# A change to a kernel

A Trainium2 kernel in Tile. Each change is traced through the code before it is run; then its result is given, and at the end why.

## The inputs

From the reference program:

~~~python
kernel_name = 'mk_conv_preact_d4_conv_nchw128_3db239'
~~~

The reference program's inputs, by name, type and shape:

~~~text
x: float32 [4, 128, 128, 128]
L0_conv_offset_w: float32 [27, 128, 3, 3]
L0_conv_offset_b: float32 [27]
L0_conv_weight: float32 [128, 128, 3, 3]
L1_conv_w3: float32 [16, 128, 5, 7]
L1_conv_w4: float32 [16, 16]
L1_conv_w5: float32 [128, 16]
L2_conv_pre_w: float32 [128]
L2_conv_pre_b: float32 [128]
L2_conv_post_w: float32 [128]
L2_conv_post_b: float32 [128]
L2_conv_dw_w: float32 [64, 1, 3, 3]
L2_conv_in_proj_w: float32 [256, 64]
L2_conv_conv_w: float32 [128, 1, 3, 3]
L2_conv_conv_b: float32 [128]
L2_conv_x_proj_w: float32 [4, 36, 128]
L2_conv_dt_w: float32 [4, 128, 4]
L2_conv_dt_b: float32 [4, 128]
L2_conv_A_logs: float32 [512, 16]
L2_conv_Ds: float32 [512]
L2_conv_out_norm_w: float32 [128]
L2_conv_out_norm_b: float32 [128]
L2_conv_out_proj_w: float32 [64, 128]
L3_conv_W: float32 [128, 128, 3, 3]
L3_conv_b: float32 [128]
~~~

## The kernel

This version passes the check below. Parts that the changes do not touch are left out, as marked.

~~~python
from contextlib import ExitStack
import numpy as np
import concourse.bass as bass
import concourse.tile as tile
from concourse import mybir
from concourse.masks import make_identity
from concourse._compat import with_exitstack
F32 = mybir.dt.float32
I32 = mybir.dt.int32
U32 = mybir.dt.uint32
AF = mybir.ActivationFunctionType
ALU = mybir.AluOpType
PSUM = bass.MemoryType.PSUM
DRAM = bass.MemoryType.DRAM
P = 128
H = 128
W = 128
HW = H * W
R = 4
N = R * W
NBLK = H // R
KK = 9
NST = 16
NDIR = 4
DTR = 4
HALF = P // 2
Q = 32
NG = 4
GN_EPS = 1e-5
PRE_EPS = 1e-6
OUT_EPS = 1e-5
MAX_OFF = max(H, W) / 4.0
THETA = 0.7
TW = W + 1
ROWS = 16
BPS = ROWS // R
SB = 8
BPB = SB // R
LOG_EXP = "natural_log_exp_and_others"
V_PREW, V_PREB, V_POSTW, V_POSTB, V_CONVB, V_ONW, V_ONB, V_B3 = range(8)
V_DTB = 8
V_DS = 12
NVEC = 16
def taps():
    order = [4] + [t for t in range(9) if t != 4]
    return [(t, t // 3 - 1, t % 3 - 1) for t in order]
def span(shift, n):
    lo, hi = max(0, -shift), n - max(0, shift)
    return slice(lo, hi), slice(lo + shift, hi + shift)
def row_span(y0, shift, top, rows=R):
    lo, hi = max(0, -(y0 + shift)), min(rows, H - (y0 + shift))
    if lo >= hi:
        return None
    return slice(lo, hi), slice(y0 + lo + shift - top, y0 + hi + shift - top)
def keep_order(tc, started):
    last = {}
    for ins in tc.nc.cur_bb.bb.instructions[started:]:
        before = last.get(ins.engine)
        if before is not None:
            tc.add_manual_dep(
                ins,
                before,
                mybir.DependencyInfo(mybir.DependencyClass.NoSync, mybir.DependencyReason.DATA),
                reason="in order",
            )
        last[ins.engine] = ins.name
MORE = None
def weave(n, order, ready=lambda t: True):
    total = n + max(step[0] for group in order for step in group if step is not MORE)
    for t in range(total):
# ... lines 71 to 78 left out
                    more = step[1](t - step[0])
                    left = left if more is None else more
            yield (t + (k + 1) / len(order)) / total
        for _ in left:
            pass
@with_exitstack
def conv_preact_kernel(ctx: ExitStack, tc: tile.TileContext, a: dict, nb: int):
    nc = tc.nc
    x_in, out = a["x"], a["out"]
    const = ctx.enter_context(tc.tile_pool(name="const", bufs=1))
    small = ctx.enter_context(tc.tile_pool(name="small", bufs=2))
    dram = ctx.enter_context(tc.tile_pool(name="dram", bufs=2, space=DRAM))
    hp = ctx.enter_context(tc.tile_pool(name="sch", bufs=4))
    bp = ctx.enter_context(tc.tile_pool(name="scb", bufs=2))
    sp = ctx.enter_context(tc.tile_pool(name="scp", bufs=2))
    pss = ctx.enter_context(tc.tile_pool(name="scps", bufs=1, space=PSUM))
    psb = ctx.enter_context(tc.tile_pool(name="bgps", bufs=1, space=PSUM))
    def load(pool, src, shape, name, **kw):
        t = pool.tile(shape, F32, name=name, **kw)
        nc.sync.dma_start(t, src)
        return t
    def bank(which, name):
        return psb.tile([P, N], F32, name=name, tag=f"bank{which}")
    waiting = []
    def store(dst, src, after=3, of=None):
        waiting.append([after, of, dst, src])
    def stored(of):
        return all(w[1] is not of for w in waiting)
    def tick():
        for w in waiting:
            w[0] -= 1
        while waiting and waiting[0][0] <= 0:
            nc.sync.dma_start(*waiting.pop(0)[2:])
    def flush():
        while waiting:
            nc.sync.dma_start(*waiting.pop(0)[2:])
    ident = const.tile([P, P], F32, name="ident")
    make_identity(nc, ident)
    started = len(tc.nc.cur_bb.bb.instructions)
    nc.scalar.preload_act_table_set(LOG_EXP)
    gmat = load(const, a["gmat"], [P, P], "gmat_sb")
    jmat = load(const, a["jmat"], [P, P], "jmat_sb")
    cmat = load(const, a["cmat"], [P, P], "cmat_sb")
    gather = load(const, a["gather"], [P, NG, P], "gather_sb")
    xbc = load(const, a["xbc"], [P, NDIR, P], "xbc_sb")
    vec = load(const, a["vec"], [P, NVEC], "vec_sb")
    def col(i):
        return vec[:, i : i + 1]
    def eps_col(value, name):
        t = const.tile([P, 1], F32, name=name)
        nc.vector.memset(t, value)
        return t
    gn_eps = eps_col(GN_EPS, "gn_eps")
    pre_eps = eps_col(PRE_EPS, "pre_eps")
    out_eps = eps_col(OUT_EPS, "out_eps")
    minus = eps_col(-1.0, "minus")
    zero = const.tile([P, 2 * P], F32, name="zero")
    nc.vector.memset(zero, 0.0)
    xdt = load(const, a["xdt"], [DTR, NDIR, P], "xdt_sb")
    dtt = load(const, a["dtt"], [DTR, NDIR, P], "dtt_sb")
    wd = const.tile([P, NDIR, P], F32, name="wd")
    for k in range(NDIR):
        pw = bank(0, "pwd")
        nc.tensor.matmul(pw[:, 0:P], xdt[:, k, :], dtt[:, k, :], start=True, stop=True)
        nc.scalar.copy(wd[:, k, :], pw[:, 0:P])
    neg_a = load(const, a["alog"], [P, NDIR, NST], "neg_a")
    nc.scalar.activation(neg_a, neg_a, AF.Exp)
    nc.vector.tensor_scalar_mul(neg_a, neg_a, -1.0)
    ds = const.tile([P, 1], F32, name="ds")
    nc.vector.reduce_sum(ds, vec[:, V_DS : V_DS + NDIR], axis=mybir.AxisListType.X)
    def blk(t, i):
        return t[:, i * N : (i + 1) * N]
    def rows_of(t, y, n):
        return t[:, y * W : (y + n) * W].rearrange("p (r w) -> p r w", w=W)
    def flat(t):
        return t.rearrange("p r w -> p (r w)")
    def rsqrt(dst, src, eps):
        nc.scalar.activation(dst, src, AF.Ln, bias=eps)
        nc.scalar.activation(dst, dst, AF.Exp, scale=-0.5)
    def gn_affine(stats):
        mv = small.tile([P, 2], F32, name="mv")
        nc.vector.bn_aggr(mv, stats)
        pm = bank(0, "pm")[:, 0:1]
        nc.tensor.matmul(pm, gmat, mv[:, 0:1], start=True, stop=True)
        d = small.tile([P, 1], F32, name="gnd")
        nc.vector.tensor_sub(d, mv[:, 0:1], pm)
        e = small.tile([P, 1], F32, name="gne")
        nc.vector.scalar_tensor_tensor(e, d, d, mv[:, 1:2], ALU.mult, ALU.add)
        pv = bank(1, "pv")[:, 0:1]
        nc.tensor.matmul(pv, gmat, e, start=True, stop=True)
        sc = small.tile([P, 1], F32, name="gnscale")
        rsqrt(sc, pv, gn_eps)
        sh = small.tile([P, 1], F32, name="gnshift")
        nc.vector.scalar_tensor_tensor(sh, pm, -1.0, sc, ALU.mult, ALU.mult)
        return sc, sh
    def new_stats(b, layer):
        return small.tile([P, NBLK, 6], F32, name=f"stats_{b}_{layer}", tag="stats", bufs=3)
    def image(name, parts=P):
        return dram.tile([parts, HW], F32, name=name)
    def layer0_table(st):
        xb = x_in[st["b"]].rearrange("c h w -> c (h w)")
        stats = new_stats(st["b"], 0)
        table = dram.tile([TW * TW, 4 * P], F32, name="table")
        tv = table.rearrange("(y x) (q c) -> y x q c", x=TW, q=4)
        xnd = image("xnd")
        with ExitStack() as s:
            lp = s.enter_context(tc.tile_pool(name="l0l", bufs=2))
            got = {}
            def fetch(j):
                got[j] = load(lp, xb[:, 2 * j * N : 2 * (j + 1) * N], [P, 2 * N], "xst", bufs=3)
            def measure(j):
                for i in range(2):
                    nc.vector.bn_stats(stats[:, 2 * j + i, :], blk(got[j], i))
            for f in weave(NBLK // 2, [[(0, fetch)], [(2, measure)]]):
                yield 0.25 * f
            sc, sh = gn_affine(stats)
            for y, q in ((0, 0), (H, 2)):
                dst = tv[y, :, q : q + 2, :].rearrange("x q c -> x (q c)")
                nc.sync.dma_start(dst[0:W], zero[0:W])
                nc.sync.dma_start(dst[W : W + 1], zero[0:1])
            for x, q, y in ((0, 0, 1), (W, 1, 1), (0, 2, 0), (W, 3, 0)):
                nc.sync.dma_start(tv[y : y + H, x, q, :], zero[:, 0:P])
            yield 0.25
            def fetch_block(i):
                got["x", i] = load(lp, blk(xb, i), [P, N], "xt", bufs=4)
            def normalise(i):
                got["n", i] = xn = lp.tile([P, N], F32, name="xn", bufs=3)
                nc.scalar.activation(xn, got["x", i], AF.Identity, bias=sh, scale=sc)
                store(blk(xnd, i), xn)
            def turn(i):
                got["t", i] = pt = bank(i % 2, "pt")
                for r in range(R):
                    nc.tensor.transpose(
                        pt[:, r * P : (r + 1) * P], got["n", i][:, r * W : (r + 1) * W], ident
                    )
            def put(i):
                y = i * R
                gt = lp.tile([P, R, P], F32, name="gt", bufs=4)
                nc.scalar.copy(gt, got["t", i])
                for q in range(4):
                    ty, tx = y + 1 - q // 2, 1 - q % 2
                    store(
                        tv[ty : ty + R, tx : tx + W, q, :].rearrange("y x c -> x y c"), gt
                    )
            for f in weave(NBLK, [[(4, put)], [(0, fetch_block), (2, normalise)], [(3, turn)]]):
                yield 0.25 + 0.75 * f
            flush()
        st["table"], st["xn"] = table, xnd
    def layer0(st):
# ... lines 228 to 230 left out
        with ExitStack() as s:
            wp = s.enter_context(tc.tile_pool(name="l0w", bufs=1))
            ow = load(wp, a["ow"], [P, KK, Q], "ow_sb")
            ob = load(wp, a["ob"].partition_broadcast(P), [P, Q], "ob_sb")
            w0 = load(wp, a["w0"], [P, KK, P], "w0_sb")
            xbase = load(wp, a["xbase"], [P, KK], "xbase_sb")
            gp = s.enter_context(tc.tile_pool(name="l0g", bufs=4))
            pp = s.enter_context(tc.tile_pool(name="l0p", bufs=2))
            mp = s.enter_context(tc.tile_pool(name="l0m", bufs=1))
            def floor_weights(pos, tag):
                shape = [P, ROWS * KK]
                whole = mp.tile(shape, I32, name=f"whole{tag}")
                nc.vector.tensor_copy(whole, pos)
                low = mp.tile(shape, F32, name=f"low{tag}")
                nc.vector.tensor_copy(low, whole)
                over = mp.tile(shape, F32, name=f"over{tag}")
# ... lines 247 to 249 left out
                frac = mp.tile(shape, F32, name=f"frac{tag}")
                nc.vector.tensor_sub(frac, pos, low)
                held = mp.tile(shape, F32, name=f"held{tag}")
# ... lines 253 to 259 left out
            def fetch_strip(j):
                y0 = j * ROWS
                top, end = max(0, y0 - 1), min(H, y0 + ROWS + 1)
                xs = pp.tile([P, ROWS + 2, W], F32, name="xs", bufs=1)
                nc.sync.dma_start(xs[:, 0 : end - top, :], rows_of(xnd, top, end - top))
                ybase = pp.tile([P, ROWS, KK], F32, name="ybase")
                nc.sync.dma_start(ybase, a["ybase"][y0 : y0 + ROWS].partition_broadcast(P))
                got["s", j] = xs, ybase, top
            def positions(j):
                y0 = j * ROWS
                xs, ybase, top = got["s", j]
                po = bank(3, "po")
                po3 = po.rearrange("p (r w) -> p r w", w=W)
                jobs = [[] for _ in range(BPS)]
# ... lines 274 to 285 left out
                pos_c = mp.tile([P, N], F32, name="pos_c")
                nc.scalar.copy(pos_c, po)
                yield
                pt = bank(3, "ptp")
                for r in range(R):
                    nc.tensor.transpose(pt[:, r * P : (r + 1) * P], pos_c[:, r * W : (r + 1) * W], ident)
                yield
                off = mp.tile([P, ROWS, Q], F32, name="off")
# ... lines 294 to 299 left out
                mask = mp.tile([P, ROWS, KK], F32, name="mask")
# ... lines 301 to 303 left out
                for axis in range(2):
                    pos = mp.tile([P, ROWS, KK], F32, name=f"pos{axis}")
# ... lines 306 to 320 left out
                idx = pp.tile([P, ROWS * KK], U32, name="idx")
                nc.vector.tensor_scalar(idx, hy, float(TW + 1), None, ALU.add)
                yield
                wt = pp.tile([P, 4, ROWS * KK], F32, name="wt")
# ... lines 325 to 327 left out
            def where(n):
                i, k = divmod(n, KK)
                return i, k, i // BPS, i % BPS
            def gather(n):
                i, k, j, q = where(n)
                if k == 0:
                    got["x", i] = load(pp, blk(xb, i), [P, N], "xres", bufs=3)
                idx = got["i", j][1]
                got["g", n] = g = gp.tile([P, R, 4, P], F32, name="g")
# ... lines 337 to 344 left out
            def weigh_low(c):
                def one(n):
                    i, k, j, q = where(n)
                    wv, g = got["i", j][0], got["g", n]
                    if c == 0:
                        got["w", n] = pw = bank(2, "pw0")
                    for r in range(R):
                        nc.scalar.activation(
                            pw[:, r * P : (r + 1) * P] if c == 0 else g[:, r, c, :],
                            g[:, r, c, :], AF.Copy, scale=wv[:, r, q, k, c : c + 1],
                        )
                return one
            def weigh(n):
                i, k, j, q = where(n)
                wv, g = got["i", j][0], got.pop(("g", n))
                pw = got.pop(("w", n)).rearrange("p (r c) -> p r c", r=R)
                for c in (1, 2):
                    nc.vector.tensor_add(pw, pw, g[:, :, c, :])
                got["v", n] = v = gp.tile([P, R, P], F32, name="v", bufs=2)
                for r in range(R):
                    nc.vector.scalar_tensor_tensor(
                        v[:, r, :], g[:, r, 3, :], wv[:, r, q, k, 3:4], pw[:, r, :], ALU.mult, ALU.add
                    )
            def turn(n):
                v = got.pop(("v", n))
                got["t", n] = pst = bank(1, "pst")
                for r in range(R):
                    nc.tensor.transpose(pst[:, r * P : (r + 1) * P], v[:, r, :], ident)
            def copy(n):
                got["c", n] = smp = pp.tile([P, N], F32, name="smp")
                nc.scalar.copy(smp, got.pop(("t", n)))
            def project(n):
                i, k, j, q = where(n)
                if k == 0:
                    got["a", i] = bank(0, "acc")
                nc.tensor.matmul(got["a", i], w0[:, k, :], got.pop(("c", n)), start=k == 0, stop=k == KK - 1)
            def add(n):
                i, k, j, q = where(n)
                if k < KK - 1:
                    return
                x1 = pp.tile([P, N], F32, name="x1")
                nc.vector.tensor_add(x1, got.pop(("a", i)), got.pop(("x", i)))
                nc.vector.bn_stats(stats_out[:, i, :], x1)
                store(blk(keep, i), x1)
            per, strips = BPS * KK, H // ROWS
            ahead = {}
            def look(n):
                j, m = divmod(n, per)
                if m == 0 and j + 1 < strips:
                    fetch_strip(j + 1)
                    ahead[j + 1] = positions(j + 1)
                if m > 1:
                    next(ahead.get(j + 1, iter(())), None)
                if m == per - 1:
                    for _ in ahead.get(j + 1, ()):
                        pass
# ... lines 401 to 410 left out
    def layer1(st):
        M = 7 * 16
        x1d, stats = st["x1"], st["stats1"]
        keep, stats_out = image("x2d"), new_stats(st["b"], 2)
        with ExitStack() as s:
            wp = s.enter_context(tc.tile_pool(name="l1w", bufs=1))
            pp = s.enter_context(tc.tile_pool(name="l1p", bufs=2))
# ... lines 418 to 422 left out
            w54 = wp.tile([M, P], F32, name="w54")
            nc.scalar.copy(w54, pw[0:M, 0:P])
            moved = []
            for n in range(2):
                t = wp.tile([M, SB, W], F32, name=f"moved{n}")
# ... lines 428 to 431 left out
            def strip(i):
                y0 = i // BPB * SB
                return max(0, y0 - 4), min(H, y0 + SB + 4)
            def fetch(i):
                if i % BPB == 0:
                    top, end = strip(i)
                    got["x", i // BPB] = xr = pp.tile([P, SB + 8, W], F32, name="xr")
                    nc.sync.dma_start(xr[:, 0 : end - top, :], rows_of(x1d, top, end - top))
            def normalise(i):
                j = i // BPB
                top, end = strip(i)
                if i % BPB == 0:
                    got["n", j] = pp.tile([P, SB + 8, W], F32, name="xn1", bufs=3)
                half = (end - top + 1) // 2
                o = slice(0, half) if i % BPB == 0 else slice(half, end - top)
                for y in range(o.start, o.stop, R):
                    sl = slice(y, min(y + R, o.stop))
                    nc.scalar.activation(
                        got["n", j][:, sl, :], got["x", j][:, sl, :], AF.Identity, bias=sh, scale=sc
                    )
            def rows_in(i):
                xn, top = got["n", i // BPB], strip(i)[0]
                got["p", i] = p1 = bank(i % 2 * 2, "p1")[0:M].rearrange("p (r w) -> p r w", w=W)
                use = [(ky, row_span(i * R, 2 * ky - 4, top)) for ky in (2, 0, 1, 3, 4)]
                use = [x for x in use if x[1] is not None]
                for n, (ky, (o, f)) in enumerate(use):
                    nc.tensor.matmul(
                        p1[:, o, :], w3[:, ky, :], xn[:, f, :], start=n == 0, stop=n == len(use) - 1
                    )
                    yield
            def copy(i):
                j, q = divmod(i, BPB)
                if q == 0:
                    got["t", j] = pp.tile([M, SB, W], F32, name="t")
                nc.scalar.copy(got["t", j][:, q * R : (q + 1) * R, :], got.pop(("p", i)))
            def move(i):
                j, q = divmod(i, BPB)
                if q == BPB - 1:
                    for kx in range(7):
                        o, f = span(3 * kx - 9, W)
                        part = slice(kx * 16, (kx + 1) * 16)
                        store(moved[j % 2][part, :, o], got["t", j][part, :, f])
            def fetch_block(i):
                got["r", i] = load(pp, blk(x1d, i), [P, N], "xr1", bufs=4)
            def columns_in(i):
                j, q = divmod(i, BPB)
                got["q", i] = p2 = bank(1, "p2")
                nc.tensor.matmul(
                    p2, w54, flat(moved[j % 2][:, q * R : (q + 1) * R, :]), start=True, stop=True
                )
            def add(i):
                x2 = pp.tile([P, N], F32, name="x2")
                nc.vector.tensor_add(x2, got.pop(("q", i)), got.pop(("r", i)))
                nc.vector.bn_stats(stats_out[:, i, :], x2)
                store(blk(keep, i), x2)
            order = [[(0, fetch), (5, copy)], [(4, rows_in), MORE], [MORE], [(9, add)], [MORE],
                     [(2, normalise), MORE], [MORE], [(8, columns_in)], [(5, move), (6, fetch_block)]]
            yield from weave(NBLK, order)
            flush()
        st["x2"], st["stats2"] = keep, stats_out
    def layer2_pre(st):
        CH = 32
        x2d, stats = st["x2"], st["stats2"]
        zd, yd = image("zd"), image("yd", HALF)
        urow, ucol = image("urow"), image("ucol")
        st["z"], st["y1"], st["u"], st["out"] = zd, yd, (urow, ucol), 0
        low = slice(0, HALF)
        with ExitStack() as s:
            wp = s.enter_context(tc.tile_pool(name="l2w", bufs=1))
            pp = s.enter_context(tc.tile_pool(name="l2p", bufs=2))
            inx = load(wp, a["inx"], [P, P], "inx_sb")
            inz = load(wp, a["inz"], [P, P], "inz_sb")
            eye2 = load(wp, a["eye2"], [P, HALF], "eye2_sb")
            convw = wp.tile([P, 6, P], F32, name="convw_sb")
            for h in range(2):
                nc.sync.dma_start(convw[h * HALF : (h + 1) * HALF], a["convw"][h].partition_broadcast(HALF))
            dww = load(wp, a["dww"], [P, 6], "dww_sb")
            yield 0.0
            diag = wp.tile([P, 6, HALF], F32, name="diag")
# ... lines 511 to 515 left out
            cms = wp.tile([P, P], F32, name="cms")
            nc.vector.tensor_scalar_mul(cms, cmat, sc)
            pb = bank(0, "pb0")[:, 0:1]
            nc.tensor.matmul(pb, cmat, sh, start=True, stop=True)
            shc = wp.tile([P, 1], F32, name="shc")
            nc.scalar.copy(shc, pb)
            yield 0.0
            got = {}
            def fetch(i):
                got["x", i] = load(pp, blk(x2d, i), [P, N], "xr2", bufs=3)
            def centre(i):
                got["d", i] = pd = bank(2, "pd2")
                nc.tensor.matmul(pd, cms, got.pop(("x", i)), start=True, stop=True)
            def square(i):
                pd = got.pop(("d", i))
                got["d", i] = d = pp.tile([P, N], F32, name="d2", bufs=3)
                nc.scalar.activation(d, pd, AF.Identity, bias=shc)
                got["s", i] = sq = pp.tile([P, N], F32, name="sq2", bufs=3)
                nc.scalar.activation(sq, pd, AF.Square, bias=shc)
            def spread_variance(i):
                got["v", i] = pv = bank(3, "pv2")
                nc.tensor.matmul(pv, jmat, got["s", i], start=True, stop=True)
            def invert(i):
                rsqrt(got["s", i], got.pop(("v", i)), pre_eps)
            def scale(i):
                d = got["d", i]
                nc.gpsimd.tensor_mul(d, d, got.pop(("s", i)))
            def window(i):
                if ("w", i) not in got:
                    got["w", i] = a, b = [
                        pp.tile([P, R + 2, W], F32, name=f"win{h}", bufs=4) for h in range(2)
                    ]
                    for edge, row in ((0, 0), (NBLK - 1, R + 1)):
                        if i == edge:
                            nc.gpsimd.memset(a[HALF:P, row, :], 0.0)
                            nc.gpsimd.memset(b[low, row, :], 0.0)
                return got["w", i]
            def affine(i):
# ... lines 554 to 559 left out
                for m, to, of in jobs:
                    for t, part in zip(window(m), (slice(HALF, P), low)):
                        nc.scalar.activation(
                            t[part, to, :], d[part, of, :], AF.Identity,
                            bias=vec[part, V_PREB : V_PREB + 1], scale=vec[part, V_PREW : V_PREW + 1],
                        )
            def shift(i):
                a, b = got["w", i]
                store(a[low, 1 : R + 2, :], a[HALF:P, 0 : R + 1, :], 2, a)
                store(b[HALF:P, 1 : R + 2, :], b[low, 0 : R + 1, :], 2, b)
            def convolve(i):
                a, b = got["w", i]
                if not (stored(a) and stored(b)):
                    flush()
                got["u", i] = px = bank(0, "px")
                got["y", i] = py = bank(1, "py")
                px3 = px.rearrange("p (r w) -> p r w", w=W)
                py3 = py[low].rearrange("p (r w) -> p r w", w=W)
# ... lines 578 to 586 left out
            def copy(i):
                j, q = divmod(i, BPB)
                if q == 0:
                    got["us", j] = pp.tile([P, SB, W], F32, name="u2")
                    got["zs", j] = pp.tile([P, SB, W], F32, name="z2")
                sl = slice(q * R, (q + 1) * R)
                nc.scalar.activation(
                    flat(got["us", j][:, sl, :]), got.pop(("u", i)), AF.Identity, bias=col(V_CONVB)
                )
                yt = pp.tile([HALF, N], F32, name="yt")
                nc.scalar.copy(yt, got.pop(("y", i))[low])
                store(blk(yd, i), yt)
            def gate(i):
                got["z", i] = pz = bank(2, "pz")
                nc.tensor.matmul(pz, inz, flat(got.pop(("w", i))[0][:, 1 : R + 1, :]), start=True, stop=True)
            def finish_strip(i):
                j, q = divmod(i, BPB)
                z = got["zs", j]
                nc.scalar.copy(flat(z[:, q * R : (q + 1) * R, :]), got.pop(("z", i)))
                if q < BPB - 1:
                    return
# ... lines 608 to 618 left out
                if y0 % CH == 0:
                    got["c"] = pp.tile([P, W, CH], F32, name="cols", bufs=1)
                o = y0 % CH
                nc.scalar.copy(got["c"][:, :, o : o + SB].rearrange("p w h -> p h w"), u)
                if (y0 + SB) % CH == 0:
                    c0 = y0 + SB - CH
                    store(
                        ucol.rearrange("p (w h) -> p w h", h=H)[:, :, c0 : c0 + CH], got["c"]
                    )
            order = [[(6, convolve), (0, fetch), (2, centre)], [MORE], [MORE], [MORE], [(2, square)],
                     [MORE], [MORE], [(3, spread_variance)], [MORE], [MORE], [(3, invert)], [MORE],
                     [MORE], [(4, affine), (5, shift)], [MORE], [MORE], [(3, scale)], [MORE], [],
                     [(6, copy)], [(6, gate)], [], [(6, finish_strip), MORE], [MORE], [MORE]]
            yield from weave(NBLK, order)
            flush()
        st["out"] = NBLK + 1
    def scan(st, pull):
        us = st["u"]
        st["y"] = ys = (image("yrow"), image("ycol"))
        seq = []
        for k in (0, 1, 3, 2):
# ... lines 640 to 644 left out
        def fetch(t):
            if t < len(seq):
                k, i, _, _ = seq[t]
                while st["out"] < (i + 1 if k == 0 else NBLK + 1):
                    pull()
                    tick()
                if not stored(us[0]):
                    flush()
                blocks[t]["u"] = load(sp, blk(us[k % 2], i), [P, N], "u", bufs=2)
        def prepare(t):
            k, i, back, second = seq[t]
            c = blocks[t]
            if k not in carries:
                carries[k] = small.tile([P, NST], F32, name="carry")
                nc.vector.memset(carries[k], 0.0)
            u = c["u"]
            pdt = pss.tile([P, N], F32, name="pdt", tag="dub")
            nc.tensor.matmul(pdt, wd[:, k, :], u, start=True, stop=True)
            yield
            dtb = col(V_DTB + k)
            e = sp.tile([P, N], F32, name="e", bufs=1)
            nc.scalar.activation(e, pdt, AF.Abs, bias=dtb)
            steps = sp.tile([P, 2, N], F32, name="steps")
            delta, du = steps[:, 0, :], steps[:, 1, :]
            nc.scalar.activation(delta, pdt, AF.Relu, bias=dtb)
            yield
            nc.scalar.activation(e, e, AF.Exp, scale=-1.0)
            yield
            one_e = sp.tile([P, N], F32, name="one_e", bufs=1)
            nc.scalar.activation(one_e, e, AF.Identity, bias=1.0)
            yield
            px = pss.tile([P, N], F32, name="pxbc", tag="dub")
            nc.tensor.matmul(px, xbc[:, k, :], u, start=True, stop=True)
            ln = sp.tile([P, N], F32, name="ln", bufs=1)
            nc.scalar.activation(ln, one_e, AF.Ln)
            yield
            nc.scalar.activation(one_e, one_e, AF.Identity, bias=minus)
            bc = sp.tile([2 * NST, N], F32, name="bc")
            nc.scalar.copy(bc, px[0 : 2 * NST])
            c["bc"] = bcd = dram.tile([2, NST, N], F32, name="bcd", bufs=4)
            store(bcd.rearrange("j s t -> (j s) t"), bc)
            yield
            nc.gpsimd.tensor_sub(e, e, one_e)
            yield
            nc.gpsimd.tensor_add(ln, ln, e)
            yield
            nc.gpsimd.tensor_add(delta, delta, ln)
            yield
            nc.gpsimd.tensor_mul(du, delta, u)
            c["steps"] = sd = dram.tile([P, 2 * N], F32, name="stepsd", bufs=4)
            store(sd, steps.rearrange("p j t -> p (j t)"))
        def spread_steps(t, g):
            blocks[t]["p", g] = p = sp.tile([P, 2, N], F32, name="spread", bufs=3)
            src = blocks[t]["steps"][g * Q : (g + 1) * Q]
            nc.sync.dma_start(
                p.rearrange("p j t -> p (j t)"), src.unsqueeze(1).to_broadcast([Q, P // Q, 2 * N])
            )
        def inputs_up(t, g):
            blocks[t]["pdu", g] = p = pss.tile([P, N], F32, name="dub", tag="dub")
            nc.scalar.copy(p, blocks[t]["p", g][:, 1, :])
        def spread_states(t, what):
            blocks[t][what] = p = bp.tile([P, NG, N], F32, name=what)
            src = blocks[t]["bc"][("bb", "cb").index(what)].rearrange("(s n) t -> s (n t)", n=NG)
            nc.sync.dma_start(
                p.rearrange("p n t -> p (n t)"), src.unsqueeze(0).to_broadcast([Q, P // Q, NG * N])
            )
        def decay(t, g, ng):
            k = seq[t][0]
            n = g * NG + ng
            pa = pss.tile([P, N], F32, name="pa", bufs=2)
            nc.scalar.activation(pa, blocks[t]["p", g][:, 0, :], AF.Exp, scale=neg_a[:, k, n : n + 1])
            blocks[t]["a", n] = pa
        def sums(t, g, half):
            c = blocks[t]
            k, i, back, second = seq[t]
            if g == 0 and half == 0:
                c["y"] = pss.tile([P, N], F32, name="yacc")
            for ng in (2 * half, 2 * half + 1):
                last = g == NG - 1 and ng == NG - 1
                nc.tensor.matmul(
                    c["y"], gather[:, g, :], c["h", g][:, ng, :],
                    start=g == 0 and ng == 0, stop=last and not second,
                )
            if last and second:
                nc.tensor.matmul(c["y"], ident, c["before"], start=False, stop=True)
        def finish(t):
            k, i, back, second = seq[t]
            y = sp.tile([P, N], F32, name="y")
            nc.scalar.copy(y, blocks[t]["y"])
            store(blk(ys[k % 2], i), y, of=ys)
            blocks[t] = None
            st["summed"] = t + 1 - 3 * NBLK
        def outputs(t, g, half):
            k, i, back, second = seq[t]
            h, cb = blocks[t]["h", g], blocks[t]["cb"]
            end = 0 if back else N - 1
            sl = slice(2 * half, 2 * half + 2)
            n = g * NG + 2 * half
            nc.scalar.copy(carries[k][:, n : n + 2].unsqueeze(2), h[:, sl, end : end + 1])
            nc.gpsimd.tensor_mul(h[:, sl, :], h[:, sl, :], cb[:, sl, :])
        for t in range(2):
            fetch(t)
        for t in range(2):
            for _ in prepare(t):
                pass
            fetch(t + 2)
        flush()
        for what in ("bb", "cb"):
            spread_states(0, what)
        for g in range(2):
            spread_steps(0, g)
        inputs_up(0, 0)
        decay(0, 0, 0)
        slots = len(seq) * NST
        for t, (k, i, back, second) in enumerate(seq):
            c = blocks[t]
            carry = carries[k]
            more = prepare(t + 2) if t + 2 < len(seq) else iter(())
            if t > 0:
                fetch(t + 3)
            for g in range(NG):
                then = (t, g + 1) if g + 1 < NG else (t + 1, 0)
                soon = (t, g + 2) if g + 2 < NG else (t + 1, g + 2 - NG)
                before = (t, g - 1) if g else (t - 1, NG - 1)
                c["h", g] = h = hp.tile([P, NG, N], F32, name="h")
                nc.vector.tensor_tensor(
                    h, c["pdu", g].unsqueeze(1).to_broadcast([P, NG, N]), c["bb"], ALU.mult
                )
                if before[0] >= 0:
                    outputs(*before, 1)
                if soon[0] < len(seq):
                    spread_steps(*soon)
                decay(t, g, 1)
                if g == 1:
                    if t + 1 < len(seq):
                        spread_states(t + 1, "bb")
                if g == 2 and t + 1 < len(seq):
                    spread_states(t + 1, "cb")
                if g == 3 and second:
                    c["before"] = load(sp, blk(ys[k % 2], i), [P, N], "before")
                for ng in range(NG):
                    n = g * NG + ng
                    if ng == 1:
                        decay(t, g, 2)
                        if g == 1 and t > 0:
                            finish(t - 1)
                    if ng == 2:
                        outputs(t, g, 0)
                        decay(t, g, 3)
                        if then[0] < len(seq):
                            inputs_up(*then)
                        if before[0] >= 0:
                            sums(*before, 0)
                    if ng == 3:
                        if before[0] >= 0:
                            sums(*before, 1)
                    o, f = h[:, ng, :], c["a", n]
                    if back:
# ... lines 803 to 805 left out
                        decay(*then, 0)
                    next(more, None)
                    yield (t * NST + n + 1) / slots
            for _ in more:
                pass
        t = len(seq) - 1
        outputs(t, NG - 1, 1)
        sums(t, 3, 0)
        sums(t, 3, 1)
        finish(t)
        flush()
    def layer2_post(st):
        CH = 16
        keep, stats_out = image("x3d"), new_stats(st["b"], 3)
        yrow, ycol = st["y"]
        urow = st["u"][0]
        with ExitStack() as s:
            wp = s.enter_context(tc.tile_pool(name="l2tw", bufs=1))
            lp = s.enter_context(tc.tile_pool(name="l2tl", bufs=3))
            pp = s.enter_context(tc.tile_pool(name="l2tp", bufs=2))
            outt = load(wp, a["outt"], [P, P], "outt_sb")
            event = load(wp, a["event"], [P, HALF], "event_sb")
            cmd = wp.tile([P, P], F32, name="cmd")
            nc.vector.tensor_scalar_mul(cmd, cmat, ds)
            po = bank(0, "po0")
            nc.tensor.matmul(po[:, 0:P], outt, cmat, start=True, stop=True)
            ow_w = wp.tile([P, P], F32, name="ow_w")
            nc.vector.tensor_scalar_mul(ow_w, po[:, 0:P], col(V_ONW))
            ow_b = wp.tile([P, P], F32, name="ow_b")
            nc.vector.tensor_scalar_mul(ow_b, po[:, 0:P], col(V_ONB))
            pe = bank(1, "pe0")
            nc.tensor.matmul(pe[0:HALF, 0:P], event, cmat, start=True, stop=True)
            evc = wp.tile([HALF, P], F32, name="evc")
            nc.scalar.copy(evc, pe[0:HALF, 0:P])
            got = {}
            def fetch(i):
                y = i * R // CH * CH
                if got.get("from") != y:
                    got["from"] = y
                    got["c"] = lp.tile([P, W, CH], F32, name="ycols", bufs=2)
                    nc.sync.dma_start(
                        got["c"], ycol.rearrange("p (w h) -> p w h", h=H)[:, :, y : y + CH]
                    )
                got["in", i] = (
                    got["c"],
                    load(lp, blk(yrow, i), [P, N], "yrl"),
                    load(lp, blk(urow, i), [P, N], "url"),
                )
            def fetch_gate(i):
                got["z", i] = load(lp, blk(st["z"], i), [P, N], "zl", bufs=5)
                got["y", i] = load(lp, blk(st["y1"], i), [HALF, N], "yl", bufs=5)
            def fetch_skip(i):
                got["x", i] = load(lp, blk(st["x2"], i), [P, N], "xl", bufs=4)
            def centre(i):
                cols, yr, ur = got.pop(("in", i))
                got["p", i] = pd = bank(0, "pd3")
                nc.tensor.matmul(pd, cmat, yr, start=True, stop=False)
                nc.tensor.matmul(pd, cmd, ur, start=False, stop=False)
                o = i * R % CH
                nc.tensor.matmul(
                    pd.rearrange("p (r w) -> p r w", w=W), cmat,
                    cols[:, :, o : o + R].rearrange("p w h -> p h w"), start=False, stop=True,
                )
            def square(i):
                p = got.pop(("p", i))
                got["d", i] = d = pp.tile([P, N], F32, name="d3", bufs=3)
                nc.scalar.copy(d, p)
                got["s", i] = sq = pp.tile([P, N], F32, name="sq3", bufs=3)
                nc.scalar.activation(sq, p, AF.Square)
            def spread_variance(i):
                got["v", i] = pv = bank(1, "pv3")
                nc.tensor.matmul(pv, jmat, got["s", i], start=True, stop=True)
            def invert(i):
                rsqrt(got["s", i], got.pop(("v", i)), out_eps)
            def gated(i):
                d = got["d", i]
                nc.gpsimd.tensor_mul(d, d, got.pop(("s", i)))
                nc.gpsimd.tensor_mul(d, d, got["z", i])
            def project(i):
                got["q", i] = pj = bank(2, "pj3")
                nc.tensor.matmul(pj, ow_w, got.pop(("d", i)), start=True, stop=False)
                nc.tensor.matmul(pj, ow_b, got.pop(("z", i)), start=False, stop=False)
                nc.tensor.matmul(pj, evc, got.pop(("y", i)), start=False, stop=True)
            def square_out(i):
                p = got.pop(("q", i))
                got["e", i] = d = pp.tile([P, N], F32, name="d4", bufs=4)
                nc.scalar.copy(d, p)
                got["t", i] = sq = pp.tile([P, N], F32, name="sq4", bufs=3)
                nc.scalar.activation(sq, p, AF.Square)
            def spread_out(i):
                got["w", i] = pv = bank(3, "pv4")
                nc.tensor.matmul(pv, jmat, got["t", i], start=True, stop=True)
            def invert_out(i):
                rsqrt(got["t", i], got.pop(("w", i)), pre_eps)
            def scale(i):
                d = got["e", i]
                nc.gpsimd.tensor_mul(d, d, got.pop(("t", i)))
            def affine(i):
                d = got["e", i]
                nc.scalar.activation(d, d, AF.Identity, bias=col(V_POSTB), scale=col(V_POSTW))
            def add(i):
                d = got.pop(("e", i))
                nc.gpsimd.tensor_add(d, d, got.pop(("x", i)))
                got["o", i] = d
            def measure(i):
                d = got.pop(("o", i))
                nc.vector.bn_stats(stats_out[:, i, :], d)
                store(blk(keep, i), d)
            def r(what):
                return lambda n: what(NBLK - 1 - n)
            def ready(n):
                return st["summed"] > min(n, NBLK - 1) and stored(st["y"])
# ... lines 918 to 921 left out
            yield from weave(NBLK, order, ready)
            flush()
        st["x3"], st["stats3"] = keep, stats_out
    def layer3(st):
        x3d, stats = st["x3"], st["stats3"]
        ob = out[st["b"]].rearrange("c h w -> c (h w)")
        with ExitStack() as s:
            wp = s.enter_context(tc.tile_pool(name="l3w", bufs=1))
            pp = s.enter_context(tc.tile_pool(name="l3p", bufs=2))
            w = load(wp, a["w_l3"], [P, KK, P], "w_l3_sb")
            for t in (1, 3, 5, 7):
                nc.vector.tensor_scalar_add(w[:, t, :], w[:, t, :], -THETA)
            nc.vector.tensor_scalar_add(w[:, 4, :], w[:, 4, :], 4.0 * THETA)
            edge = wp.tile([P, P], F32, name="edge")
# ... lines 936 to 938 left out
            def strip(i):
                y0 = i // BPB * SB
                return max(0, y0 - 1), min(H, y0 + SB + 1)
            def fetch(i):
                if i % BPB == 0:
                    top, end = strip(i)
                    got["x", i // BPB] = xr = pp.tile([P, SB + 2, W], F32, name="xr3", bufs=4)
                    nc.sync.dma_start(xr[:, 0 : end - top, :], rows_of(x3d, top, end - top))
            def normalise(i):
                j = i // BPB
                top, end = strip(i)
                if i % BPB == 0:
                    got["n", j] = pp.tile([P, SB + 2, W], F32, name="xn3", bufs=3)
                half = (end - top + 1) // 2
                o = slice(0, half) if i % BPB == 0 else slice(half, end - top)
                nc.scalar.activation(
                    got["n", j][:, o, :], got["x", j][:, o, :], AF.Identity, bias=sh, scale=sc
                )
            def convolve(i):
                y, top = i * R, strip(i)[0]
                xn = got["n", i // BPB]
                got["p", i] = p = bank(i % 3, "p3").rearrange("p (r w) -> p r w", w=W)
                jobs = []
                for t, ty, tx in taps():
# ... lines 963 to 975 left out
            def add(i):
                y, top = i * R, strip(i)[0]
                o = pp.tile([P, N], F32, name="o")
                at = slice(y - top, y - top + R)
                nc.vector.scalar_tensor_tensor(
                    o, flat(got.pop(("p", i))), col(V_B3), flat(got["x", i // BPB][:, at, :]), ALU.add, ALU.add
                )
                store(blk(ob, i), o)
            order = [[(0, fetch), (4, convolve), MORE], [MORE], [MORE], [MORE], [(5, add)], [MORE], [MORE],
                     [(2, normalise)], [MORE], [MORE], [MORE], [MORE], [MORE]]
            yield from weave(NBLK, order)
            flush()
    def chain(parts):
        total = sum(w for _, w in parts)
        done = 0.0
        for stage, w in parts:
            for f in stage:
                yield None if f is None else (done + w * f) / total
            done += w
    def rest(stage, when):
        first = 0.0
        while not when():
            first = next(stage)
            tick()
        return ((f - first) / (1.0 - first) for f in stage)
    def drain(gen):
        for _ in gen:
            tick()
    def together(main, side):
        at = 0.0
        def pull():
            nonlocal at
            f = next(side, 1.0)
            at = at if f is None else f
            return f is not None
        for f in main(pull):
            while at < f and pull():
                pass
            tick()
        drain(side)
    sts = [{"b": b} for b in range(nb)]
    last = nb - 1
    def head(b):
        return [(layer0_table(sts[b]), 12), (layer0(sts[b]), 28), (layer1(sts[b]), 14), (layer2_pre(sts[b]), 36)]
    def tail(b):
        return [(layer2_post(sts[b]), 16), (layer3(sts[b]), 22)]
    first = head(0)
    drain(chain(first[:3]))
    begun = rest(first[3][0], lambda: sts[0].get("out", 0) >= 10)
    for b in range(nb):
        side = [(begun, 18)] if b == 0 else tail(b - 1)
        if b < last:
            side += head(b + 1)
        else:
            side = [(stage, 2.5 * w) for stage, w in side] + [(layer2_post(sts[b]), 33)]
        together(lambda pull: scan(sts[b], pull), chain(side))
    drain(layer3(sts[last]))
    keep_order(tc, started)
def layouts(i):
    def c(v):
        return np.ascontiguousarray(v)
    def taps_first(w):
        o, ci, kh, kw = w.shape
        return c(w.transpose(1, 2, 3, 0).reshape(ci, kh * kw, o))
    def rows(v, top, shape):
        z = np.zeros(shape, v.dtype)
        z[top : top + v.shape[0]] = v
        return z
# ... lines 1044 to 1053 left out
    x["w4"] = c(np.tile(i["L1_conv_w4"], (1, 7)))
    x["w5"] = c(i["L1_conv_w5"].T)
    x["inx"] = c(np.tile(i["L2_conv_in_proj_w"][:P].T, (2, 1)))
    x["inz"] = rows(i["L2_conv_in_proj_w"][P:].T, HALF, (P, P))
    cw, dw = i["L2_conv_conv_w"].reshape(P, KK).T, i["L2_conv_dw_w"].reshape(HALF, KK)
    x["convw"] = c(np.stack([rows(cw[0:3], 0, (6, P)), cw[3:9]]))
    x["dww"] = c(np.concatenate([dw[:, 3:9], rows(dw[:, 0:3].T, 0, (6, HALF)).T], axis=0))
    xp = i["L2_conv_x_proj_w"]
    x["xdt"] = c(xp[:, :DTR].transpose(1, 0, 2))
    x["dtt"] = c(i["L2_conv_dt_w"].transpose(2, 0, 1))
    x["xbc"] = np.zeros((P, NDIR, P), f)
    x["xbc"][:, :, 0 : 2 * NST] = xp[:, DTR:].transpose(2, 0, 1)
    al = i["L2_conv_A_logs"].reshape(NDIR, NG, Q, P // Q, NG)
    x["alog"] = c(al.transpose(2, 3, 0, 1, 4).reshape(P, NDIR, NST))
    ow = np.zeros((P, P), f)
    ow[:, 1::2] = i["L2_conv_out_proj_w"].T
    x["outt"] = c(ow.T)
    x["w_l3"] = taps_first(i["L3_conv_W"])
    v = [i[n] for n in ("L2_conv_pre_w", "L2_conv_pre_b", "L2_conv_post_w", "L2_conv_post_b", "L2_conv_conv_b",
                        "L2_conv_out_norm_w", "L2_conv_out_norm_b", "L3_conv_b")]
    x["vec"] = c(np.stack(v + list(i["L2_conv_dt_b"]) + list(i["L2_conv_Ds"].reshape(NDIR, P)), axis=1))
    x["gmat"] = np.kron(np.eye(P // 4, dtype=f), np.full((4, 4), 0.25, f))
    x["jmat"] = np.full((P, P), 1.0 / P, f)
    x["cmat"] = eye - x["jmat"]
    x["gather"] = np.zeros((P, NG, P), f)
    for g in range(NG):
        x["gather"][:, g, g * Q : (g + 1) * Q] = np.repeat(np.eye(Q, dtype=f), P // Q, axis=0)
    x["event"] = c((np.repeat(np.eye(HALF, dtype=f), 2, axis=1) * (np.arange(P) % 2 == 0).astype(f)).T)
    x["eye2"] = np.tile(np.eye(HALF, dtype=f), (2, 1))
    x["ybase"] = (np.arange(H)[:, None] - 1 + ka // 3).astype(f)
# ... lines 1084 to 1086 left out
def kernel(**inputs):
    import concourse.bacc as _bacc
    import concourse.tile as _tile
    from concourse import mybir as _mybir
    from concourse.bass_utils import run_bass_kernel_spmd as _run
    arrays = layouts({k: np.asarray(v) for k, v in inputs.items()})
    nc = _bacc.Bacc("TRN2", target_bir_lowering=False, num_devices=1)
    args, feed = {}, {}
    for name, v in arrays.items():
        feed[f"in_{name}_dram"] = v
        args[name] = nc.dram_tensor(f"in_{name}_dram", v.shape, _mybir.dt.from_np(v.dtype), kind="ExternalInput").ap()
    args["out"] = nc.dram_tensor("out_0_dram", arrays["x"].shape, F32, kind="ExternalOutput").ap()
    with _tile.TileContext(nc) as tc:
        conv_preact_kernel(tc, args, arrays["x"].shape[0])
    r = _run(nc, [feed], core_ids=[0])
    return r.results[0]["out_0_dram"]
~~~

## The check

Each version is built for the chip and then run in the instruction-level simulator with its race detector on. The run must end, and the outputs must be finite and agree with the reference within bounds. A version can fail by a data race, a semaphore race, a deadlock, NaN or inf, wrong values, a read of memory that it has not written, or a refusal by the build. The simulator fills memory that was never written with NaN and refuses most reads of bytes that still belong to an earlier tile. Tile gives a tile its slot at its first write; tiles of one tag take their slots in the order in which the code first writes them, while other ready work may be reordered; a deadlock over slots is found when the kernel is built.

## Change 1, to the kernel above

~~~diff
--- before.py
+++ after.py
@@ -88,9 +88,6 @@
     const = ctx.enter_context(tc.tile_pool(name="const", bufs=1))
     small = ctx.enter_context(tc.tile_pool(name="small", bufs=2))
     dram = ctx.enter_context(tc.tile_pool(name="dram", bufs=2, space=DRAM))
-    hp = ctx.enter_context(tc.tile_pool(name="sch", bufs=4))
-    bp = ctx.enter_context(tc.tile_pool(name="scb", bufs=2))
-    sp = ctx.enter_context(tc.tile_pool(name="scp", bufs=2))
     pss = ctx.enter_context(tc.tile_pool(name="scps", bufs=1, space=PSUM))
     psb = ctx.enter_context(tc.tile_pool(name="bgps", bufs=1, space=PSUM))
     def load(pool, src, shape, name, **kw):
@@ -134,13 +131,17 @@
     minus = eps_col(-1.0, "minus")
     zero = const.tile([P, 2 * P], F32, name="zero")
     nc.vector.memset(zero, 0.0)
-    xdt = load(const, a["xdt"], [DTR, NDIR, P], "xdt_sb")
-    dtt = load(const, a["dtt"], [DTR, NDIR, P], "dtt_sb")
     wd = const.tile([P, NDIR, P], F32, name="wd")
-    for k in range(NDIR):
-        pw = bank(0, "pwd")
-        nc.tensor.matmul(pw[:, 0:P], xdt[:, k, :], dtt[:, k, :], start=True, stop=True)
-        nc.scalar.copy(wd[:, k, :], pw[:, 0:P])
+    with tc.tile_pool(name="steps", bufs=1) as wp:
+        xdt = load(wp, a["xdt"], [DTR, NDIR, P], "xdt_sb")
+        dtt = load(wp, a["dtt"], [DTR, NDIR, P], "dtt_sb")
+        for k in range(NDIR):
+            pw = bank(0, "pwd")
+            nc.tensor.matmul(pw[:, 0:P], xdt[:, k, :], dtt[:, k, :], start=True, stop=True)
+            nc.scalar.copy(wd[:, k, :], pw[:, 0:P])
+    hp = ctx.enter_context(tc.tile_pool(name="sch", bufs=4))
+    bp = ctx.enter_context(tc.tile_pool(name="scb", bufs=2))
+    sp = ctx.enter_context(tc.tile_pool(name="scp", bufs=2))
     neg_a = load(const, a["alog"], [P, NDIR, NST], "neg_a")
     nc.scalar.activation(neg_a, neg_a, AF.Exp)
     nc.vector.tensor_scalar_mul(neg_a, neg_a, -1.0)
@@ -664,7 +665,7 @@
             dtb = col(V_DTB + k)
             e = sp.tile([P, N], F32, name="e", bufs=1)
             nc.scalar.activation(e, pdt, AF.Abs, bias=dtb)
-            steps = sp.tile([P, 2, N], F32, name="steps")
+            steps = sp.tile([P, 2, N], F32, name="steps", bufs=1)
             delta, du = steps[:, 0, :], steps[:, 1, :]
             nc.scalar.activation(delta, pdt, AF.Relu, bias=dtb)
             yield
@@ -679,7 +680,7 @@
             nc.scalar.activation(ln, one_e, AF.Ln)
             yield
             nc.scalar.activation(one_e, one_e, AF.Identity, bias=minus)
-            bc = sp.tile([2 * NST, N], F32, name="bc")
+            bc = sp.tile([2 * NST, N], F32, name="bc", bufs=1)
             nc.scalar.copy(bc, px[0 : 2 * NST])
             c["bc"] = bcd = dram.tile([2, NST, N], F32, name="bcd", bufs=4)
             store(bcd.rearrange("j s t -> (j s) t"), bc)
@@ -729,7 +730,7 @@
                 nc.tensor.matmul(c["y"], ident, c["before"], start=False, stop=True)
         def finish(t):
             k, i, back, second = seq[t]
-            y = sp.tile([P, N], F32, name="y")
+            y = sp.tile([P, N], F32, name="y", bufs=1)
             nc.scalar.copy(y, blocks[t]["y"])
             store(blk(ys[k % 2], i), y, of=ys)
             blocks[t] = None
@@ -781,7 +782,7 @@
                 if g == 2 and t + 1 < len(seq):
                     spread_states(t + 1, "cb")
                 if g == 3 and second:
-                    c["before"] = load(sp, blk(ys[k % 2], i), [P, N], "before")
+                    c["before"] = load(sp, blk(ys[k % 2], i), [P, N], "before", bufs=1)
                 for ng in range(NG):
                     n = g * NG + ng
                     if ng == 1:
@@ -815,7 +816,7 @@
         finish(t)
         flush()
     def layer2_post(st):
-        CH = 16
+        CH = 32
         keep, stats_out = image("x3d"), new_stats(st["b"], 3)
         yrow, ycol = st["y"]
         urow = st["u"][0]
@@ -852,10 +853,10 @@
                     load(lp, blk(urow, i), [P, N], "url"),
                 )
             def fetch_gate(i):
-                got["z", i] = load(lp, blk(st["z"], i), [P, N], "zl", bufs=5)
-                got["y", i] = load(lp, blk(st["y1"], i), [HALF, N], "yl", bufs=5)
+                got["z", i] = load(lp, blk(st["z"], i), [P, N], "zl", bufs=4)
+                got["y", i] = load(lp, blk(st["y1"], i), [HALF, N], "yl", bufs=4)
             def fetch_skip(i):
-                got["x", i] = load(lp, blk(st["x2"], i), [P, N], "xl", bufs=4)
+                got["x", i] = load(lp, blk(st["x2"], i), [P, N], "xl", bufs=3)
             def centre(i):
                 cols, yr, ur = got.pop(("in", i))
                 got["p", i] = pd = bank(0, "pd3")
@@ -1016,9 +1017,9 @@
     sts = [{"b": b} for b in range(nb)]
     last = nb - 1
     def head(b):
-        return [(layer0_table(sts[b]), 12), (layer0(sts[b]), 28), (layer1(sts[b]), 14), (layer2_pre(sts[b]), 36)]
+        return [(layer0_table(sts[b]), 11), (layer0(sts[b]), 27), (layer1(sts[b]), 13), (layer2_pre(sts[b]), 33)]
     def tail(b):
-        return [(layer2_post(sts[b]), 16), (layer3(sts[b]), 22)]
+        return [(layer2_post(sts[b]), 20), (layer3(sts[b]), 24)]
     first = head(0)
     drain(chain(first[:3]))
     begun = rest(first[3][0], lambda: sts[0].get("out", 0) >= 10)
@@ -1027,7 +1028,7 @@
         if b < last:
             side += head(b + 1)
         else:
-            side = [(stage, 2.5 * w) for stage, w in side] + [(layer2_post(sts[b]), 33)]
+            side = [(stage, 2.2 * w) for stage, w in side] + [(layer2_post(sts[b]), 33)]
         together(lambda pull: scan(sts[b], pull), chain(side))
     drain(layer3(sts[last]))
     keep_order(tc, started)
~~~

### Trace

**1. The diff, hunk by hunk.**
- `hp`, `bp` and `sp` open later, after `wd` is built.
- `xdt` and `dtt` move from `const` to a short pool `steps`, closed after the four `pwd` matmuls.
- Tag `steps` in `sp`: 2 slots to 1.
- Tag `bc` in `sp`: 2 slots to 1.
- Tag `y` in `finish`: 2 slots to 1.
- Tag `before`: 2 slots to 1.
- `layer2_post`: `CH` 16 to 32, so `ycols` becomes [P, 128, 32].
- `zl` and `yl`: 5 to 4 slots. `xl`: 4 to 3.
- Weights in `head`, `tail` and the last side chain change, which affects only the interleaving.

**2. Pool `steps`.** `xdt` and `dtt` are read only by `nc.tensor.matmul(pw[:, 0:P], xdt[:, k, :], dtt[:, k, :], ...)`, inside the `with`. Later code reads `wd`, which stays in `const`. Nothing reads the old names afterwards. Reuse of those bytes by `hp` is an ordinary dependency on the pool's releases. This closes.

**3. Space while `layer2_post` runs beside `scan`, in bytes per partition.**
- const: ident 512, gmat/jmat/cmat 1536, gather 2048, xbc 2048, vec 64, zero 1024, wd 2048, neg_a 256, and small columns 160, giving about 9700.
- small: stats 3 x 768, carries and scalars, about 2750.
- hp: 4 x 8192 = 32768. bp: 2 tags x 2 x 8192 = 32768.
- sp: u 4096, e 2048, steps 4096, one_e 2048, ln 2048, bc 2048, spread 12288, y 2048, before 2048, giving 32768.
- l2tw: 2816. l2tl: ycols 32768, yrl 6144, url 6144, zl 8192, yl 8192, xl 6144, giving 67584. l2tp: 6144 + 6144 + 8192 + 6144 = 26624.

The total is about 207800, against roughly 212992 usable. As a delta, `ycols` adds 16384, the three gate and skip tags give back 6144, `sp` gives back 10240 and `const` gives back 4096. The sum falls by 4096 from the version that builds. Other stages only gain room.

**4. `CH = 32`.** `fetch` uses `y = i * R // CH * CH`. For i=31, y=96 and columns 96..127 are read. For i=24, y=96 still. For i=23, y=64. `centre` takes `o = i * R % CH`: 28 for i=31 and 28 for i=23, so o+R is at most 32. Every slice is in bounds. The `order` list there is left out, so the exact pipeline depth over `zl`, `yl` and `xl` cannot be traced.

**5. Tag `y`.** `finish(t - 1)` runs once per block, at g=1, ng=1. Its store is queued with `after=3`, and `together` calls `tick()` after each yield. The next `finish` comes 16 yields later, so the DMA has been issued by then. This closes.

**6. Tag `before`.** The load is at g=3 of block t. Its reader, `sums(t, 3, 1)`, is emitted at g=0, ng=3 of block t+1. The next load is at g=3 of t+1, after that reader. One slot is enough.

**7. Tags `steps` and `bc` in the steady state.** `prepare(t + 2)` is advanced one piece per slot. Its `bc` store is queued around n=5 and its `steps` store around n=10 of 16. Three ticks later both are issued, before the next block's `Relu` at about n=1. One slot holds in the loop.

**8. The same tags in the prologue.** The printed code is:
`for t in range(2): for _ in prepare(t): pass` followed by `fetch(t + 2)`, then `flush()`.
The yields of `prepare` are swallowed here, so `together` never ticks. Does anything else issue the store of block 0's `steps` before block 1 writes the tag?
- `prepare(0)` ends with `store(sd, ...)`, which only appends to `waiting`.
- `fetch(2)` pulls and ticks only while `st["out"] < i + 1` for k=0. The lines that build `seq` are partly left out, but k=0 comes first and the condition is written for ascending i. For b=0, `rest` has already run until `out >= 10`, so i=2 and i=3 need no pull.
- `if not stored(us[0]): flush()` looks for entries whose `of` is `urow`. The `steps` and `bc` stores carry `of=None`. Any `urow` store left from `layer2_pre` was already flushed by `fetch(0)`, and nothing has added one since.

So both block 0 stores stay unissued through `prepare(1)`.

**9. Does the late store merely delay, or close a cycle?** Emission order on the sync queue is: load u0, load u1, load u2 (after `prepare(0)`), load u3 (after `prepare(1)`), then from `flush()` the stores bc0, steps0, bc1, steps1.
- In `prepare(1)`, `nc.scalar.activation(delta, pdt, AF.Relu, bias=dtb)` is the first write of steps1. With one slot it needs steps0 released, and that release needs the DMA steps0 -> `stepsd`.
- That DMA stands behind load u3 on the sync engine. `keep_order` adds an edge from each instruction to the previous one on its engine, so the scheduler may not lift it ahead.
- Load u3 writes tag `u` with `bufs=2`. u0 and u1 took the slots, u2 took u0's, and u3 needs u1's.
- u1's last reader is `nc.gpsimd.tensor_mul(du, delta, u)` in `prepare(1)`, which writes steps1 and reads the `delta` made by that `Relu`.

The circle is: Relu(steps1) -> store steps0 -> load u3 -> mul on u1 -> Relu(steps1).

**10. Check against two slots.** With the old two slots, steps1 takes a free slot, the mul runs, u3 loads and `flush()` issues the stores. The cycle comes only from the new `bufs=1`. `bc` has a similar one: `nc.scalar.copy(bc, px[...])` of block 1 waits for store bc0, also behind load u3. Scalar order holds that copy after the `Relu` and before no escape.

**11. Weighing.** Space, indices, `y` and `before` close. The prologue cycle rests on no timing: slot release, in-order sync issue through `keep_order` and the two `u` slots force it on every schedule. It is met at the first image, when slots are handed out during the build. The forecast is a deadlock over the single `steps` slot in `scan`'s prologue.

Verdict before the run: it deadlocks (chance of passing: 4 in 100).

### Result

The version deadlocked.

~~~text
DeadlockException: Deadlock detected!
Tile pxbc_14986 (needed by I-14987, InstMatmult from kernel.py::678) is waiting for a slot of tag 'dub' of pool 'scps' (bufs=1); all of that tag's slots are held by pdt_14977.
Tile steps_14981 (needed by I-14982, InstActivation from kernel.py::670) is waiting for a slot of tag 'steps' (without tag= or offset=, a tile's tag is its name) of pool 'scp' (bufs=1); all of that tag's slots are held by steps_14957.
Tile u_14999 (needed by I-15000, InstDMACopy from kernel.py::95) is waiting for a slot of tag 'u' (without tag= or offset=, a tile's tag is its name) of pool 'scp' (bufs=2); all of that tag's slots are held by u_14949, u_14975.
If the tiles on a line above must be live at the same time, raise bufs= for their tag or give some of them another tag.
  line 1100, in kernel: with _tile.TileContext(nc) as tc:
~~~

## Trying a fix

Step 9 found this fault. `steps_14981` is block 1's tile and its holder `steps_14957` is block 0's. `u_14999` is u3, waiting behind u1 (`u_14949`) and u2 (`u_14975`). `pxbc_14986` is a consequence, since `pdt_14977` awaits the blocked `Relu`. Block 0's stores must be issued before `prepare(1)`.

~~~diff
--- before.py
+++ after.py
@@ -749,4 +749,5 @@
             for _ in prepare(t):
                 pass
+            flush()
             fetch(t + 2)
         flush()
~~~

The stores bc0 and steps0 now precede load u3 on the sync queue, so both single slots are released before block 1 writes them, and everything these stores wait for is emitted earlier. The last `flush()` stays. No memory is added. The remaining risk is the depth over four `zl` and `yl` and three `xl` slots, whose `order` is left out; a deadlock there could have been hidden. Chance of passing: 86 in 100.

The patched version passed the check.

The pass confirms that the patch cures the fault and keeps every line of the change. It also changes the order of two loads: u2's load now follows block 0's stores, and u3's load follows block 1's. "Block 0's stores must be issued before `prepare(1)`" asks too much: only block 0's `steps` store must go, and ahead of u3's load (not run). No run tested the other cuts alone; the patched version was not run on a chip.

## Why change 1 failed

The deciding rule comes from the code and the message: the DMA that releases a slot must not stand, on an ordered queue, behind an instruction that needs the write which that slot blocks.

Before the change a second `steps` slot protected these lines: block 1 wrote there, so the late store held nothing up.

On a chip. The build stops while the instructions are being ordered, so no program exists and nothing reaches a chip.

The trace in hindsight. The forecast was right, and by the real cause. Step 9 decided it, after step 8 showed that the stores stay queued; the message and the pass bear both out.

Step 10 is false in "`bc` has a similar one". Block 1's `bc` copy would wait for store bc0 behind load u3, but the mul that frees u1 needs only earlier scalar results (`delta`, `ln`, `e`, `one_e`), not that copy. With `steps` at two slots, a single `bc` slot delays and closes no circle (not run). The message names no `bc` tile, but that does not test this, since the blocked `Relu` stands ahead of that copy in scalar order.

The sums in step 3 recount correctly, and the pass of the patched version agrees with steps 5 to 7. Step 8 leaned on left-out lines for the order of `seq` and for where the `urow` stores are queued.

To carry over. When a tile's `bufs` is cut and its releasing DMA is queued in a deferred list, check each stretch where no tick runs, such as a prologue, for loads that come before that DMA on the ordered queue. Follow each load's slot back to see whether it needs the write now blocked.
